# A change to a kernel

A Trainium2 kernel in raw Bass. Each change is traced through the code before it is run; then its result is given, and at the end why.

## The inputs

The reference program's inputs, by name, type and shape:

~~~text
x: float32 [2, 256, 512]
ctx_4096: float32 [2, 512, 512]
L0_attn_norm_w: float32 [512]
L0_attn_in_proj_w: float32 [18560, 512]
L0_attn_conv_w: float32 [10240, 4]
L0_attn_conv_b: float32 [10240]
L0_attn_dt_bias: float32 [128]
L0_attn_A_log: float32 [128]
L0_attn_Dp: float32 [128]
L0_attn_gnorm_w: float32 [8192]
L0_attn_out_proj_w: float32 [512, 8192]
L0_xattn_x1_scale: float32 [1]
L0_xattn_x1_zp: float32 [1]
L0_xattn_x2_scale: float32 [1]
L0_xattn_x2_zp: float32 [1]
L0_ffn_up: float32 [16, 32, 128]
L0_ffn_down: float32 [16, 128, 32]
L0_ffn_perm: int32 [512]
~~~

## The kernel

This version passes the check below. Parts that the changes do not touch are left out, as marked.

~~~python
from contextlib import ExitStack
import concourse.bass as bass
from concourse import mybir
F32 = mybir.dt.float32
F32R = mybir.dt.float32r
BF16 = mybir.dt.bfloat16
I32 = mybir.dt.int32
ALU = mybir.AluOpType
ACT = mybir.ActivationFunctionType
P = 128
BATCH, SEQ, D = 2, 256, 512
TOK = BATCH * SEQ
TT = TOK // P
DK = D // P
GROUPS, HEADS, HD = 8, 128, 64
# ... lines 16 to 18 left out
CT = GC // P
STEPS = GROUPS * CT
TAPS = 4
PAR = TAPS + 1
NIN = 2 + 2 * CT
NCONV = 2 + CT
LEAD = 1
LEAD_CONV = 2
EARLY = 6
EPS = 1e-5
W_RING, RAW_RING = 6, 6
WO_RING, RAWO_RING = 4, 2
E_RING = 4
MASKED = -1e30
CTX = 512
# ... lines 34 to 40 stand in the diff
FIRST_LOADED, FIRST_CAST = 14, 13
def wait(eng, sem, value):
# ... lines 43 to 47 left out
def is_last(n):
    return isinstance(n, int) and n == GROUPS - 1
# ... lines 50 to 55 left out
def step_tiles(n, t):
# ... lines 57 to 61 left out
    back = (n, ("g", t - 1)) if t else (n - 1, ("g", CT - 1))
# ... lines 63 to 94 left out
def lagged(n, t, lag):
    return (n, t - lag) if t >= lag else (n - 1, t - lag + CT)
# ... lines 97 to 102 stand in the diff
        def psum(name, shape):
            return ctx.enter_context(nc.psum_tensor(name, shape, F32))
        def sem(name):
            return ctx.enter_context(nc.semaphore(name))
        res = sb("res", [P, TT, D])
        h_hi = sb("h_hi", [P, DK, TOK], F32R)
        h_lo = sb("h_lo", [P, DK, TOK], F32R)
        raw = sb("raw", [P, RAW_RING, DK * P])
        w_hi = sb("w_hi", [P, W_RING, DK * P], F32R)
        w_lo = sb("w_lo", [P, W_RING, DK * P], F32R)
        rawo = sb("rawo", [P, RAWO_RING, D])
        wo_hi = sb("wo_hi", [P, WO_RING, D], F32R)
        wo_lo = sb("wo_lo", [P, WO_RING, D], F32R)
# ... lines 116 to 124 left out
        z_hi = sb("z_hi", [P, 4, TOK], F32R)
        z_lo = sb("z_lo", [P, 4, TOK], F32R)
        sq = sb("sq", [P, TOK])
        sqsum = sb("sqsum", [P, TOK])
        ident_b = sb("ident_b", [P, P], BF16)
        ident = sb("ident", [P, P])
        ones = sb("ones", [P, 1])
# ... lines 132 to 145 left out
        half = sb("half", [P, 2, TT])
        stats = sb("stats", [P, TT, 6])
        mv = sb("mv", [P, TT, 2])
        rstd = sb("rstd", [P, TT])
# ... lines 150 to 153 left out
        qs = sb("qs", [P, 4])
        qd = sb("qd", [P, 8])
# ... lines 156 to 170 stand in the diff
        ps_y = psum("ps_y", [P, 512])
        ps_t = psum("ps_t", [P, 512])
# ... lines 173 to 176 left out
        s_raw = [sem(f"raw_loaded{i}") for i in range(RAW_RING)]
# ... lines 178 to 183 left out
        s_olo = sem("wo_lo_done")
# ... lines 185 to 187 left out
        s_taps = sem("taps_done")
# ... lines 189 to 191 left out
        s_gate = sem("gate_done")
        s_t = sem("turn_ready")
        s_tf = sem("turn_free")
# ... lines 195 to 201 left out
        s_z1 = sem("y_free")
        s_z = sem("z_done")
        s_zhi = sem("z_hi_done")
        s_zlo = sem("z_lo_done")
        s_sq = sem("square_done")
        s_sqs = sem("square_sum_done")
        s_ss = sem("token_sum_ready")
        s_ms = sem("mean_square_done")
        s_r = sem("rms_done")
        s_ou = sem("wo_used")
        s_oin = sem("out_half_ready")
        s_of = sem("out_added")
# ... lines 214 to 216 left out
        s_v = sem("vector_step")
# ... lines 218 to 234 left out
        s_perm = sem("perm_loaded")
        s_pk = sem("perm_kept")
# ... lines 237 to 240 left out
        s_q2 = sem("context_quantised")
        s_ffw = sem("ffn_loaded")
        s_tp = sem("take_put_ready")
        s_uph = sem("up_hi_done")
        s_upl = sem("up_lo_done")
        s_cq = sem("q2_sums_ready")
        s_cr = sem("q2_sums_kept")
        s_ev = sem("variance_ready")
# ... lines 249 to 276 stand in the diff
        sp_e, sp_w, sp_v, sp_a = (gate[:, i, :] for i in range(4))
        sp_c, sp_l = e_flat[:, 4, :], e_flat[:, 5, :]
        dt_h, acs = z[:, 0, :], z[:, 1, :]
        one_row, sp_r, r1 = sq[:, :], sqsum[:, :], e_flat[:, 6, :]
        perm_row_i = perm_row[:, :].bitcast(I32)
        wdt_raw = rawo[:, 0, :]
        dt_slot = WO_RING - 1
        e1 = e_flat[:, 0:TT, :]
        q1 = e_flat[:, 4:6, :].rearrange("p a n -> p (a n)").bitcast(BF16).rearrange("p (t d) -> p t d", t=TT)
# ... lines 286 to 298 stand in the diff
            return ps_o[:, t, :]
        def feature_bank(k):
            return (ps_in[:, 0, :], ps_in[:, 1, :], ps_y[:, :], ps_t[:, :])[k]
# ... lines 302 to 324 left out
        def _(sp):
# ... lines 326 to 379 left out
            sp.wait_ge(s_acs, 16 * 3)
            load_rows(0, 0)
            sp.wait_ge(s_rows[0], 16)
            load_rows(0, 1)
            load_first(12, 13)
            sp.wait_ge(s_rows[1], 16)
# ... lines 386 to 395 left out
            sp.dma_start(perm_row_i, perm.partition_broadcast(P)).then_inc(s_perm, 16)
            sp.dma_start(perm_col_i[:, :], perm_by_part).then_inc(s_perm, 16)
# ... lines 398 to 400 left out
                step(GROUPS - 1, t)
            load_out(GROUPS - 1, CT - 1)
# ... lines 403 to 418 stand in the diff
            pool.affine_select(out=sel[:, :], in_=sel[:, :], compare_op=ALU.is_ge, fill=0.0, base=0,
                               pattern=[[1, P]], channel_multiplier=-HD).then_inc(s_pp, 1)
# ... lines 421 to 427 left out
            for k, two in enumerate((slice(0, 2), slice(2, 4))):
                pool.wait_ge(s_var, 2 * k + 2)
                pool.tensor_tensor(rstds[:, :, two], rstds[:, :, two], half[:, :, two], ALU.pow).then_inc(s_rst, 1)
            pool.wait_ge(s_pa, 1)
            pool.wait_ge(s_nt, TT)
            pool.tensor_tensor(wo_lo[:, dt_slot, :], wdt_raw, wo_hi[:, dt_slot, :].bitcast(F32),
                               ALU.subtract).then_inc(s_dtw, 1)
            def split(j, slot):
                pool.wait_ge(s_hi, j + 1)
                wait(pool, s_in, j - W_RING + 1)
                pool.tensor_tensor(w_lo[:, slot, :], raw[:, slot, :], w_hi[:, slot, :].bitcast(F32),
                                   ALU.subtract).then_inc(s_lo, 1)
# ... lines 440 to 510 left out
            last_m = GROUPS - 1
# ... lines 512 to 514 left out
            split_out(last_m, CT - 2)
            add_square(last_m, CT - 2)
            split_out(last_m, CT - 1)
# ... lines 518 to 526 stand in the diff
                act.wait_ge(s_raw[slot], loaded)
                wait(act, s_in, j - W_RING + 1)
                act.activation(w_hi[:, slot, :], raw[:, slot, :], ACT.Copy).then_inc(s_hi, 1)
            def cast_in(n, tile):
                cast(tile_index(n, tile), w_slot(n, tile), raw_count(n, tile))
            def cast_out(m, q):
                act.wait_ge(s_rawo[q % RAWO_RING], (CT // RAWO_RING * 16) * m + 16 * (q // RAWO_RING + 1))
                wait(act, s_ou, CT * m + q - WO_RING + 1)
                act.activation(wo_hi[:, q % WO_RING, :], rawo[:, q % RAWO_RING, :], ACT.Copy).then_inc(s_ohi, 1)
            def tap0(n, tile):
# ... lines 537 to 539 left out
                if tile[0] == "h":
                    wait(act, s_z1, CT * n + tile[1] - 3)
                else:
                    act.wait_ge(s_sc, 2 * n + 2)
                at = param_slot(tile) * PAR
                act.activation(conv_dst(tile), in_bank(n, tile), ACT.Identity, scale=curc[:, at + 3:at + 4],
                               bias=curc[:, at + 4:at + 5]).then_inc(s_tap0, 1)
            def tanh_of(c, order, dst):
                act.wait_ge(s_taps, c + 1)
# ... lines 549 to 552 left out
            def tap0_first(tile):
                act.wait_ge(s_in, tile_index(0, tile) + 1)
                par, at = conv_par_of(tile)
                act.activation(conv_dst(tile), in_bank(0, tile), ACT.Identity, scale=par[:, at + 3:at + 4],
                               bias=par[:, at + 4:at + 5]).then_inc(s_tap0, 1)
            def gate_tanh(m, q):
                act.wait_ge(s_in, tile_index(m, ("g", q)) + 1)
                wait(act, s_gate, CT * m + q)
                act.activation(gth[:, :], in_bank(m, ("g", q)), ACT.Tanh, scale=0.5).then_inc(s_gth, 1)
            def exps(m, q):
# ... lines 563 to 566 left out
                for late in (0, 1):
                    for hh in range(2):
                        for b in range(BATCH):
                            h = 2 * q + hh
                            a = e[:, q % E_RING, hh, 2, b, :] if late else e[:, q % E_RING, hh, 0:2, b, :]
                            last = act.activation(a, a, ACT.Exp, bias=nag[:, 2 * b + late, h:h + 1])
                    last.then_inc(s_exp, 1)
            def start_residual(k):
# ... lines 575 to 591 stand in the diff
                act.activation(craw[:, c % C_RING, :], craw[:, c % C_RING, :], ACT.Relu, scale=qd[:, 1:2], bias=qs[:, 3:4])\
                   .then_inc(s_cs, 1)
            def context_keep(c):
                act.wait_ge(s_cc, c + 1)
                act.activation(q2[:, c, :], craw[:, c % C_RING, :], ACT.Identity, bias=offset[:, :]).then_inc(s_q2, 1)
            def dt_softplus():
                act.wait_ge(s_dt, 1)
                act.activation(sp_a, ps_y[:, :], ACT.Abs, bias=hcol[:, 0:1]).then_inc(s_dta, 1)
                act.wait_ge(s_dta, 1)
                act.activation(sp_e, sp_a, ACT.Exp, scale=-1.0).then_inc(s_dta, 1)
                act.wait_ge(s_dta, 2)
                act.activation(sp_l, sp_e, ACT.Ln, bias=1.0).then_inc(s_dta, 1)
                act.wait_ge(s_dta, 3)
                act.activation(sp_r, sp_l, ACT.Exp, scale=-1.0).then_inc(s_dta, 1)
# ... lines 606 to 612 left out
            def scores_kept():
                act.wait_ge(s_sc, 1)
                src = ps_t[:, :].rearrange("p (b k i) -> p b k i", b=BATCH, k=2)
# ... lines 616 to 619 left out
                act.activation(gm[:, 2, :, :].rearrange("p b i -> p (b i)"), ps_y[:, 0:BATCH * P], ACT.Copy,
                               scale=0.25).then_inc(s_gm, 1)
# ... lines 622 to 695 left out
            last_m = GROUPS - 1
            gate_tanh(last_m, CT - 2)
            exps(last_m, CT - 1)
            context_keep(CT - 1)
            cast_out(last_m, CT - 2)
# ... lines 701 to 707 stand in the diff
            act.preload_act_table(ACT.Gelu)
            def norm_scale(t):
# ... lines 710 to 734 stand in the diff
        @block.vector
        def _(dve):
            chain = [0]
            def step_of(ins):
                chain[0] += 1
                ins.then_inc(s_v, 1)
                dve.wait_ge(s_v, chain[0])
# ... lines 742 to 744 left out
            for k, pair in enumerate(((0, 1), (2, 3))):
                two = slice(pair[0], pair[1] + 1)
                for t in pair:
                    dve.wait_ge(s_x[t], 16)
                    dve.bn_stats(stats[:, t, :], res[:, t, :]).then_inc(s_v, 1)
                for t in pair:
                    dve.wait_ge(s_v, 4 * k + 2)
                    dve.bn_aggr(mv[:, t, :], stats[:, t, :]).then_inc(s_v, 1)
                dve.wait_ge(s_v, 4 * k + 4)
                dve.tensor_scalar(rstds[:, 0, two], mv[:, two, 1], EPS, None, ALU.add).then_inc(s_var, 1)
# ... lines 755 to 792 left out
            def skip_params():
                dve.wait_ge(s_skip, 1)
                step_of(dve.tensor_scalar(skipgn[:, :, 0:CT], ps_t[:, 0:GROUPS * CT]
                                          .rearrange("p (g t) -> p g t", g=GROUPS), 0.5, None, ALU.mult))
# ... lines 797 to 803 stand in the diff
                for k in range(2):
                    dve.reciprocal(qd[:, k:k + 1], qs[:, 2 * k:2 * k + 1])
                    dve.tensor_scalar(qd[:, 2 + k:3 + k], qs[:, 2 * k + 1:2 * k + 2], -128.0, None, ALU.add)
                step_of(dve.tensor_tensor(qd[:, 4:5], qs[:, 0:1], qs[:, 2:3], ALU.mult))
# ... lines 808 to 814 stand in the diff
            def context_round(c):
                dve.wait_ge(s_cs, c + 1)
                dve.tensor_scalar(craw[:, c % C_RING, :], craw[:, c % C_RING, :], 255.0, MAGIC, ALU.min, ALU.add)\
                   .then_inc(s_cc, 1)
# ... lines 819 to 829 stand in the diff
                y = dst.rearrange("p (b s) -> p b s", b=BATCH)
                src = bank.rearrange("p (b s) -> p b s", b=BATCH)
# ... lines 832 to 837 left out
                last.then_inc(s_taps, 1)
            def silu_of(c, order, dst):
                dve.wait_ge(s_cth, c + 1)
                dve.scalar_tensor_tensor(dst, th[:, order % 2, :], 1.0, dst, ALU.add, ALU.mult).then_inc(s_conv, 1)
# ... lines 842 to 845 left out
            def gated(m, q):
                dve.wait_ge(s_gth, CT * m + q + 1)
                dve.scalar_tensor_tensor(gate[:, q % 4, :], gth[:, :], 1.0, in_bank(m, ("g", q)), ALU.add, ALU.mult)\
                   .then_inc(s_gate, 1)
# ... lines 850 to 914 left out
            def add_output(t):
                dve.scalar_tensor_tensor(res[:, t, :], out_bank(t), rgrp[:, t:t + 1], res[:, t, :],
                                         ALU.mult, ALU.add).then_inc(s_of, 1)
# ... lines 918 to 993 left out
            last_m = GROUPS - 1
# ... lines 995 to 997 left out
            decays_diagonal(last_m, CT - 1)
            skip_and_gate(last_m, CT - 2)
            gated(last_m, CT - 1)
# ... lines 1001 to 1092 stand in the diff
                (lh, ll), (rh, rl) = lhs, rhs
                pe.matmul(dst, lh, rh, start=first, stop=False)
                pe.matmul(dst, lh, rl, start=False, stop=False)
                return pe.matmul(dst, ll, rh, start=False, stop=last)
# ... lines 1097 to 1105 left out
            for k in range(DK):
                pe.wait_ge(s_nlo, k + 1)
                cols = slice(k * P, (k + 1) * P)
# ... lines 1109 to 1113 left out
            pe.matmul(ps_t[:, 0:GROUPS * CT], sel[:, :], d2[:, :], start=True, stop=True).then_inc(s_skip, 1)
            def project_tile(j, slot, bank):
                pe.wait_ge(s_lo, j + 1)
                for k in range(DK):
                    cols = slice(k * P, (k + 1) * P)
# ... lines 1119 to 1157 left out
            def scores(n):
# ... lines 1159 to 1169 left out
                for b in range(BATCH):
                    at = b * SEQ + P
# ... lines 1172 to 1174 left out
            def outputs(m, q):
                u = CT * m + q
                pe.wait_ge(s_tf, u + 1)
                pe.wait_ge(s_ma, u + 1)
                pe.wait_ge(s_mb, u + 1)
                wait(pe, s_z1, u)
                if q == 0:
                    pe.wait_ge(s_gm, 2 * m + 2)
                for b in range(BATCH):
                    at = b * SEQ
# ... lines 1185 to 1195 left out
            def token_sums(m):
                pe.wait_ge(s_tf, CT * (m + 1) + 2)
                pe.wait_ge(s_sqs, (CT - 1) * (m + 1))
                for t in range(TT):
# ... lines 1200 to 1214 stand in the diff
                pe.wait_ge(s_olo, u + 1)
                if is_first(m) and q == 0:
                    pe.wait_ge(s_taps, conv_index(0, ("h", 2)) + 1)
                    pe.wait_ge(s_gate, 1)
                for t in range(TT):
                    cols = slice(t * P, (t + 1) * P)
                    if q == 0:
# ... lines 1222 to 1230 stand in the diff
                turn(*lagged(n, t, 1))
                outputs(*lagged(n, t, 2))
                for tile in tiles[1:]:
# ... lines 1234 to 1262 left out
            last_m = GROUPS - 1
            turn(last_m, CT - 1)
            outputs(last_m, CT - 2)
# ... lines 1266 to 1294 stand in the diff
                    at = k * 2 * P + (t % 2) * P
# ... lines 1296 to 1333 stand in the diff
                wait(pe, s_gl, i - 1)
                for w, p in ((up_hi, p_hi), (up_hi, p_lo), (up_lo, p_hi)):
                    for j in heads:
                        r = slice(FD * j, FD * (j + 1))
                        last = pe.matmul(ps_o[:, j, :], w[r, k, :], p[r, k, :], start=(w is up_hi and p is p_hi),
                                         stop=(w is up_lo), skip_group_check=True)
                last.then_inc(s_up, 1)
            def down_product(k):
                pe.wait_ge(s_gl, 2 * k + 2)
                for h in range(4 * k, 4 * k + 4):
# ... lines 1344 to 1368 stand in the diff
    w = np.asarray(i["L0_attn_in_proj_w"])
    bcn = GROUPS * P
    def tiles(rows):
# ... lines 1372 to 1410 left out
def kernel(**inputs):
# ... lines 1412 to 1415 left out
    laid = lay_out(np, inputs)
    arrays, args = {}, []
    for name in _INS:
# ... lines 1419 to 1425 stand in the diff
~~~

## The check

Each version is built for the chip and then run in the instruction-level simulator with its race detector on. The run must end, and the outputs must be finite and agree with the reference within bounds. A version can fail by a data race, a semaphore race, a deadlock, NaN or inf, wrong values, a read of memory that it has not written, or a refusal by the build. The simulator fills memory that was never written with NaN and refuses most reads of bytes that still belong to an earlier tile.

## Change 1, to the kernel above

~~~diff
--- before.py
+++ after.py
@@ -34,7 +34,7 @@
 C_RING = 4
 FH, FD, FM = 16, 32, 128
 WARM = 16
-WARM_A, WARM_B = 18, 20
+WARM_B = 14
 MAGIC = 1.5 * 2.0 ** 23
 B_STEP, C_STEP = 4, 6
 FIRST_STEPS = 4
@@ -97,6 +97,7 @@
 def decoder_layer(nc, x, ctx_in, w_in, w_dt, w_out, conv_first, conv_par, norm_w, dt_bias, a_log, d_skip,
                   gnorm, quant, up, down, perm, perm_by_part, out):
     acs_dram = nc.dram_tensor("acs_rows", [HEADS, 3, BATCH, P], F32, kind="Internal").ap()
+    x2_dram = nc.dram_tensor("x2_rows", [D, TOK], F32, kind="Internal").ap()
     with ExitStack() as ctx:
         def sb(name, shape, dt=F32):
             return ctx.enter_context(nc.sbuf_tensor(name, shape, dt))
@@ -156,15 +157,16 @@
         qa = sb("qa", [P, TT])
         qb = sb("qb", [P, TT])
         rowq = sb("rowq", [P, TT])
+        rowsum = sb("rowsum", [P, TT])
+        shift = sb("shift", [P, TT])
         ones_b = sb("ones_b", [P, P], BF16)
         perm_row = sb("perm_row", [P, D])
         iota_row = sb("iota_row", [P, D])
         perm_col_i = sb("perm_col_i", [P, DK], I32)
-        perm_col = sb("perm_col", [P, DK])
         dcol = sb("dcol", [P, DK])
         craw = sb("craw", [P, C_RING, D])
         offset = sb("offset", [P, 1])
-        negrow = sb("negrow", [1, P])
+        zero_point = sb("zero_point", [P, P])
         q2 = sb("q2", [P, BATCH * DK, D], BF16)
         ps_in = psum("ps_in", [P, 2, 512])
         ps_o = psum("ps_o", [P, TT, 512])
@@ -249,28 +251,31 @@
         s_ep = sem("rstd_ready")
         s_aff = sem("quant_scales")
         s_x1 = sem("norm_scaled")
+        s_rn = sem("norm_rounded")
         s_q1 = sem("norm_quantised")
         s_q1t = sem("q1_turned")
         s_q1a = sem("q1T_kept_scalar")
         s_q1v = sem("q1T_kept_vector")
         s_late = sem("residual_finished")
-        s_rs = sem("q1_sums_ready")
         s_rq = sem("row_terms_ready")
         s_pr = sem("product_ready")
-        s_px = sem("row_terms_added")
-        s_f = sem("features")
+        s_px = sem("product_added")
+        s_lnm = sem("layernorm_terms")
+        s_f = sem("features_scalar")
+        s_fv = sem("features_vector")
+        s_xt = sem("residual_turned")
+        s_xk = sem("residual_turned_kept")
+        s_xs = sem("residual_rows_stored")
+        s_xg = sem("residual_rows_gathered")
         s_ft = sem("features_turned")
         s_fhi = sem("features_hi")
         s_flo = sem("features_lo")
         s_p = sem("features_permuted")
-        s_phi = sem("permuted_hi")
         s_plo = sem("permuted_lo")
         s_up = sem("up_ready")
         s_gl = sem("gelu_done")
         s_dn = sem("down_ready")
-        s_dlo = sem("down_split")
-        s_fin = sem("ffn_ready")
-        s_store = sem("out_tile_ready")
+        s_store = sem("out_rows_ready")
         s_out = sem("out_stored")
         e_flat = e[:, :, :, :, :, :].rearrange("p s h k b i -> p (s h k b i)").rearrange("p (a n) -> p a n", n=TOK)
         v = gate
@@ -286,13 +291,14 @@
         q1T = e_flat[:, 6:8, :].rearrange("p a n -> p (a n)").bitcast(BF16)\
             .rearrange("p (b k n) -> p b k n", b=BATCH, k=DK)
         take = w_hi[:, 0:DK, :]
-        put = w_lo[:, 0:DK, :]
         up_raw = raw[:, 0, :].rearrange("p (k m) -> p k m", k=DK)
         down_sb = raw[:, 1, :].rearrange("p (h d) -> p h d", h=FH)
         up_hi, up_lo = (w[:, DK, :].rearrange("p (k m) -> p k m", k=DK) for w in (w_hi, w_lo))
         colrow = craw[0:1, 0:BATCH, :]
         f_hi, f_lo = h_hi, h_lo
         p_hi, p_lo = z_hi, z_lo
+        x2_turned = [raw[:, RAW_RING - DK + k, :] for k in range(DK)]
+        x2_rows = [rawo[:, 0, :], rawo[:, 1, :], z[:, 0, :], z[:, 1, :]]
         gel = [gate[:, i:i + 2, :] for i in (0, 2)] + [hid[:, i:i + 2, :] for i in (0, 2)] + \
             [e_flat[:, i:i + 2, :] for i in (4, 6, 8)] + [bc[:, :, :]]
         def out_bank(t):
@@ -403,16 +409,17 @@
             sp.wait_ge(s_lo, NIN * GROUPS)
             sp.dma_start(raw[:, 0, :], up).then_inc(s_ffw, 16)
             sp.dma_start(raw[:, 1, :], down).then_inc(s_ffw, 16)
-            for t in range(TT):
-                sp.wait_ge(s_store, t + 1)
-                sp.dma_start(out[t * P:(t + 1) * P, :], res[:, t, :]).then_inc(s_out, 16)
-            sp.wait_ge(s_out, 16 * TT)
+            for k in range(DK):
+                sp.wait_ge(s_xk, k + 1)
+                sp.dma_start(x2_dram[k * P:(k + 1) * P, :], x2_turned[k]).then_inc(s_xs, 16)
+            sp.wait_ge(s_out, 16 * DK)
         @block.gpsimd
         def _(pool):
             pool.memset(offset[:, :], -(MAGIC + 128.0))
             pool.memset(half[:, :, :], -0.5).then_inc(s_pp, 1)
             pool.memset(ident[:, :], 0.0).then_inc(s_pp, 1)
             pool.memset(sel[:, :], 1.0).then_inc(s_pp, 1)
+            pool.memset(zero_point[:, :], 0.0)
             pool.wait_ge(s_pp, 3)
             pool.affine_select(out=ident[:, :], in_=ident[:, :], compare_op=ALU.not_equal, fill=1.0, base=0,
                                pattern=[[-1, P]], channel_multiplier=1).then_inc(s_pp, 1)
@@ -518,9 +525,24 @@
             group_rms(last_m)
             pool.wait_ge(s_uph, 1)
             pool.tensor_tensor(up_lo, up_raw, up_hi.bitcast(F32), ALU.subtract).then_inc(s_upl, 1)
-            for k, tiles in enumerate((slice(0, 2), slice(2, 4), slice(0, 2), slice(2, 4))):
+            def rstd_of(k, two):
                 pool.wait_ge(s_ev, k + 1)
-                pool.tensor_tensor(rstd[:, tiles], rstd[:, tiles], half[:, 0, tiles], ALU.pow).then_inc(s_ep, 1)
+                pool.tensor_tensor(rstd[:, two], rstd[:, two], half[:, 0, two], ALU.pow).then_inc(s_ep, 1)
+            front, back = slice(0, 2), slice(2, 4)
+            rstd_of(0, front)
+            rstd_of(1, back)
+            rstd_of(2, front)
+            rstd_of(3, back)
+            pool.wait_ge(s_perm, 32)
+            pool.wait_ge(s_xs, 16 * DK)
+            for k in range(DK):
+                pool.indirect_dma_start(x2_rows[k], None, x2_dram[:, :],
+                                        bass.IndirectOffsetOnAxis(ap=perm_col_i[:, k:k + 1], axis=0))\
+                    .then_inc(s_xg, 16)
+            for k in range(DK):
+                pool.wait_ge(s_store, k + 1)
+                pool.indirect_dma_start(out[:, :], bass.IndirectOffsetOnAxis(ap=perm_col_i[:, k:k + 1], axis=0),
+                                        x2_rows[k], None).then_inc(s_out, 16)
         @block.scalar
         def _(act):
             def cast(j, slot, loaded):
@@ -575,17 +597,22 @@
                 act.wait_ge(s_v, 2 * TT + 2)
                 act.activation(res[:, k, :], res[:, k, :], ACT.Identity, scale=resc[:, 0, k:k + 1],
                                bias=resc[:, 1, k:k + 1]).then_inc(s_res, 1)
-            def z_high_and_square(m, q):
+            def z_high(m, q):
                 u = CT * m + q
                 act.wait_ge(s_z, u + 1)
                 wait(act, s_ou, u - 3)
                 act.activation(z_hi[:, q % 4, :], z[:, q % 2, :], ACT.Copy,
                                scale=curs[:, CT + q:CT + q + 1]).then_inc(s_zhi, 1)
+            def square(m, q):
+                act.wait_ge(s_z, CT * m + q + 1)
                 if q == 0:
                     wait(act, s_ss, m)
                 else:
                     wait(act, s_sqs, (CT - 1) * m + q - 1)
                 act.activation(sqsum[:, :] if q == 0 else sq[:, :], z[:, q % 2, :], ACT.Square).then_inc(s_sq, 1)
+            def z_high_and_square(m, q):
+                z_high(m, q)
+                square(m, q)
             def context_scale(c):
                 act.wait_ge(s_ctx[c % C_RING], 16 * (c // C_RING + 1))
                 act.wait_ge(s_qd, 1)
@@ -701,7 +728,8 @@
             z_high_and_square(last_m, CT - 2)
             gate_tanh(last_m, CT - 1)
             cast_out(last_m, CT - 1)
-            z_high_and_square(last_m, CT - 1)
+            square(last_m, CT - 1)
+            z_high(last_m, CT - 1)
             act.wait_ge(s_ffw, 32)
             act.wait_ge(s_in, NIN * GROUPS)
             act.activation(up_hi, up_raw, ACT.Copy).then_inc(s_uph, 1)
@@ -710,25 +738,58 @@
                 act.wait_ge(s_aff, t // 2 + 1)
                 act.activation(e1[:, t, :], res[:, t, :], ACT.Relu, scale=qa[:, t:t + 1],
                                bias=qb[:, t:t + 1]).then_inc(s_x1, 1)
-            act.wait_ge(s_cq, 1)
-            act.activation(colrow, ps_in[0:1, :, :], ACT.Copy).then_inc(s_cr, 1)
-            for t in range(TT):
-                norm_scale(t)
+            def norm_keep(t):
+                act.wait_ge(s_rn, t + 1)
+                act.activation(q1[:, t, :], e1[:, t, :], ACT.Identity, bias=offset[:, :],
+                               accum_out=rowsum[:, t:t + 1]).then_inc(s_q1, 1)
+            def column_sums(b):
+                act.wait_ge(s_cq, b + 1)
+                act.activation(colrow[:, b, :], ps_in[0:1, b, :], ACT.Copy).then_inc(s_cr, 1)
+            def normalise(t):
+                act.wait_ge(s_lnm, t // 2 + 1)
+                act.activation(e1[:, t, :], res[:, t, :], ACT.Identity, scale=rstd[:, t:t + 1],
+                               bias=shift[:, t:t + 1]).then_inc(s_f, 1)
+            column_sums(0)
+            column_sums(1)
+            norm_scale(0)
+            norm_scale(1)
+            norm_keep(0)
+            norm_keep(1)
             act.wait_ge(s_q1t, 1)
-            act.activation(q1T[:, 0, :, :], ps_y[:, :].bitcast(BF16).rearrange("p (k n) -> p k n", k=DK), ACT.Copy)\
-               .then_inc(s_q1a, 1)
+            act.activation(q1T[:, 0, 0:2, :], ps_y[:, :].bitcast(BF16).rearrange("p (k n) -> p k n", k=DK)[:, 0:2, :],
+                           ACT.Copy).then_inc(s_q1a, 1)
+            norm_scale(2)
+            norm_scale(3)
+            norm_keep(2)
+            norm_keep(3)
             act.wait_ge(s_q1t, 2)
             act.activation(q1T[:, 1, 0:2, :], ps_t[:, :].bitcast(BF16).rearrange("p (k n) -> p k n", k=DK)[:, 0:2, :],
                            ACT.Copy).then_inc(s_q1a, 1)
+            act.activation(q1T[:, 1, 2:4, :],
+                           ps_in[:, 1, :].bitcast(BF16).rearrange("p (k n) -> p k n", k=DK)[:, 2:4, :],
+                           ACT.Copy).then_inc(s_q1a, 1)
+            def finish_residual(t):
+                act.wait_ge(s_rq, 1)
+                if t < TT - 1:
+                    act.wait_ge(s_f, t + 1)
+                else:
+                    act.wait_ge(s_fv, 1)
+                act.activation(res[:, t, :], res[:, t, :], ACT.Identity, bias=rowq[:, t:t + 1]).then_inc(s_late, 1)
+            normalise(0)
+            normalise(1)
+            finish_residual(0)
+            finish_residual(1)
+            normalise(2)
+            finish_residual(2)
             act.wait_ge(s_ft, 1)
+            act.activation(f_hi[:, 0, :], feature_bank(0), ACT.Copy).then_inc(s_fhi, 1)
+            act.activation(f_hi[:, 1, :], feature_bank(1), ACT.Copy).then_inc(s_fhi, 1)
+            finish_residual(3)
+            act.activation(f_hi[:, 2, :], feature_bank(2), ACT.Copy).then_inc(s_fhi, 1)
+            act.activation(f_hi[:, 3, :], feature_bank(3), ACT.Copy).then_inc(s_fhi, 1)
+            act.wait_ge(s_xt, 1)
             for k in range(DK):
-                act.activation(f_hi[:, k, :], feature_bank(k), ACT.Copy).then_inc(s_fhi, 1)
-            act.wait_ge(s_rq, 1)
-            for t in range(TT):
-                act.activation(res[:, t, :], res[:, t, :], ACT.Identity, bias=rowq[:, t:t + 1]).then_inc(s_late, 1)
-            for k in range(DK):
-                act.wait_ge(s_p, k + 1)
-                act.activation(p_hi[:, k, :], feature_bank(k), ACT.Copy).then_inc(s_phi, 1)
+                act.activation(x2_turned[k], out_bank(k), ACT.Copy).then_inc(s_xk, 1)
             for i in range(FH // 2):
                 act.wait_ge(s_up, i + 1)
                 act.activation(gel[i], up_banks(i), ACT.Gelu).then_inc(s_gl, 1)
@@ -797,7 +858,6 @@
             def perm_numbers():
                 dve.wait_ge(s_perm, 32)
                 dve.tensor_copy(perm_row[:, :], perm_row_i).then_inc(s_pk, 1)
-                dve.tensor_copy(perm_col[:, :], perm_col_i[:, :]).then_inc(s_pk, 1)
             def quant_steps():
                 dve.wait_ge(s_pp, 4)
                 dve.tensor_copy(ident_b[:, :], ident[:, :])
@@ -808,7 +868,7 @@
                 step_of(dve.tensor_scalar(qd[:, 5:6], qd[:, 2:3], -1.0, None, ALU.mult))
             def quant_terms():
                 dve.wait_ge(s_iota, 1)
-                dve.tensor_scalar(negrow[:, :], iota_row[0:1, 0:P], 0.0, qd[0:1, 5:6], ALU.mult, ALU.add)
+                dve.tensor_scalar(zero_point[0:1, :], iota_row[0:1, 0:P], 0.0, qd[0:1, 5:6], ALU.mult, ALU.add)
                 dve.tensor_scalar(qd[:, 6:7], qd[:, 2:3], float(D), None, ALU.mult)
                 dve.scalar_tensor_tensor(qd[:, 7:8], qd[:, 3:4], -1.0, qd[:, 4:5], ALU.mult, ALU.mult)\
                    .then_inc(s_qd, 1)
@@ -819,11 +879,9 @@
             def one_hot(k):
                 if k == 0:
                     dve.wait_ge(s_iota, 2)
-                    dve.wait_ge(s_pk, 2)
+                    dve.wait_ge(s_pk, 1)
                     dve.wait_ge(s_in, LEAD + NIN * GROUPS - 1)
                 dve.tensor_scalar(take[:, k, :], perm_row[:, :], dcol[:, k:k + 1], None, ALU.is_equal)\
-                   .then_inc(s_tp, 1)
-                dve.tensor_scalar(put[:, k, :], iota_row[:, :], perm_col[:, k:k + 1], None, ALU.is_equal)\
                    .then_inc(s_tp, 1)
             def taps_of(c, dst, bank, par, at):
                 dve.wait_ge(s_tap0, c + 1)
@@ -1001,92 +1059,89 @@
             z_low(last_m, CT - 2)
             skip_and_gate(last_m, CT - 1)
             z_low(last_m, CT - 1)
-            for k in range(DK):
-                one_hot(k)
             mean_square(last_m)
-            def variance(tiles):
+            dve.wait_ge(s_r, GROUPS)
+            def statistics(t):
+                dve.bn_stats(stats[:, t, :], res[:, t, :]).then_inc(s_v, 1)
+                chain[0] += 1
+            def add_attention(t):
+                dve.wait_ge(s_oin, t + 1)
+                add_output(t)
+                dve.wait_ge(s_of, TT * last_m + t + 1)
+                statistics(t)
+            def moments(two):
                 dve.wait_ge(s_v, chain[0])
-                for t in tiles:
+                for t in range(two.start, two.stop):
                     dve.bn_aggr(mv[:, t, :], stats[:, t, :]).then_inc(s_v, 1)
                 chain[0] += 2
                 dve.wait_ge(s_v, chain[0])
-                two = slice(tiles[0], tiles[0] + 2)
                 dve.tensor_scalar(rstd[:, two], mv[:, two, 1], EPS, None, ALU.add).then_inc(s_ev, 1)
-            def statistics(t):
-                dve.bn_stats(stats[:, t, :], res[:, t, :]).then_inc(s_v, 1)
-                chain[0] += 1
-            def quant_scales(tiles):
-                two = slice(tiles[0], tiles[0] + 2)
+            def quant_scales(two):
+                dve.wait_ge(s_ep, 1 + two.start // 2)
                 step_of(dve.tensor_scalar(qa[:, two], rstd[:, two], qd[:, 0:1], None, ALU.mult))
                 step_of(dve.tensor_tensor(qb[:, two], mv[:, two, 0], qa[:, two], ALU.mult))
                 dve.tensor_scalar(qb[:, two], qb[:, two], -1.0, qs[:, 1:2], ALU.mult, ALU.add).then_inc(s_aff, 1)
+            def norm_terms(two):
+                dve.wait_ge(s_ep, 3 + two.start // 2)
+                dve.scalar_tensor_tensor(shift[:, two], mv[:, two, 0], -1.0, rstd[:, two], ALU.mult, ALU.mult)\
+                   .then_inc(s_lnm, 1)
             def round_norm(t):
                 dve.wait_ge(s_x1, t + 1)
-                step_of(dve.tensor_scalar(e1[:, t, :], e1[:, t, :], 255.0, MAGIC, ALU.min, ALU.add))
-                dve.tensor_scalar(q1[:, t, :], e1[:, t, :], -(MAGIC + 128.0), None, ALU.add).then_inc(s_q1, 1)
-            def normalise(t):
-                dve.wait_ge(s_ep, 3 + t // 2)
-                dve.tensor_scalar(e1[:, t, :], res[:, t, :], mv[:, t, 0:1], rstd[:, t:t + 1],
-                                  ALU.subtract, ALU.mult).then_inc(s_f, 1)
-            dve.wait_ge(s_r, GROUPS)
-            for pair in ((0, 1), (2, 3)):
-                for t in pair:
-                    if t < TT - 1:
-                        dve.wait_ge(s_oin, t + 1)
-                    else:
-                        dve.wait_ge(s_ou, STEPS)
-                    add_output(t)
-                dve.wait_ge(s_of, TT * last_m + pair[1] + 1)
-                for t in pair:
-                    statistics(t)
-                if 2 in pair:
-                    dve.wait_ge(s_ep, 1)
-                    quant_scales((0, 1))
-                variance(pair)
+                dve.tensor_scalar(e1[:, t, :], e1[:, t, :], 255.0, MAGIC, ALU.min, ALU.add).then_inc(s_rn, 1)
+            def add_product(t):
+                dve.wait_ge(s_pr, t + 1)
+                dve.scalar_tensor_tensor(res[:, t, :], out_bank(t), qd[:, 4:5], res[:, t, :],
+                                         ALU.mult, ALU.add).then_inc(s_px, 1)
+                dve.wait_ge(s_px, t + 1)
+                statistics(t)
+            front, back = slice(0, 2), slice(2, 4)
+            add_attention(0)
+            add_attention(1)
+            moments(front)
+            add_attention(2)
+            quant_scales(front)
+            dve.wait_ge(s_oin, 4)
+            add_output(3)
             round_norm(0)
+            dve.wait_ge(s_of, TT * GROUPS)
+            statistics(3)
             round_norm(1)
-            dve.wait_ge(s_ep, 2)
-            quant_scales((2, 3))
+            moments(back)
+            one_hot(0)
+            quant_scales(back)
+            dve.wait_ge(s_q1t, 1)
+            dve.tensor_copy(q1T[:, 0, 2:4, :], ps_y[:, :].bitcast(BF16).rearrange("p (k n) -> p k n", k=DK)[:, 2:4, :])\
+               .then_inc(s_q1v, 1)
             round_norm(2)
             round_norm(3)
-            dve.wait_ge(s_q1t, 2)
-            dve.tensor_copy(q1T[:, 1, 2:4, :], ps_in[:, 1, :].bitcast(BF16).rearrange("p (k n) -> p k n", k=DK)[:, 2:4, :])\
-               .then_inc(s_q1v, 1)
-            def add_product(t):
-                dve.wait_ge(s_pr, t + 1)
-                step_of(dve.scalar_tensor_tensor(res[:, t, :], out_bank(t), qd[:, 4:5], res[:, t, :],
-                                                 ALU.mult, ALU.add))
-                statistics(t)
+            one_hot(1)
             add_product(0)
             add_product(1)
-            variance((0, 1))
+            moments(front)
             add_product(2)
-            normalise(0)
-            normalise(1)
+            norm_terms(front)
+            dve.wait_ge(s_q1, TT)
+            dve.tensor_scalar(rowq[:, :], rowsum[:, :], qd[:, 6:7], qd[:, 7:8], ALU.subtract, ALU.mult)               .then_inc(s_rq, 1)
             add_product(3)
-            variance((2, 3))
-            dve.wait_ge(s_rs, 1)
-            dve.tensor_scalar(rowq[:, :], ps_y[:, 0:TT], qd[:, 6:7], qd[:, 7:8], ALU.subtract, ALU.mult)\
-               .then_inc(s_rq, 1)
-            normalise(2)
-            normalise(3)
+            moments(back)
+            one_hot(2)
+            one_hot(3)
+            norm_terms(back)
+            dve.tensor_scalar(e1[:, 3, :], res[:, 3, :], mv[:, 3, 0:1], rstd[:, 3:4],
+                              ALU.subtract, ALU.mult).then_inc(s_fv, 1)
             for k in range(DK):
                 dve.wait_ge(s_fhi, k + 1)
                 dve.tensor_tensor(f_lo[:, k, :], feature_bank(k), f_hi[:, k, :].bitcast(F32), ALU.subtract)\
                    .then_inc(s_flo, 1)
             for k in range(DK):
-                dve.wait_ge(s_phi, k + 1)
+                dve.wait_ge(s_p, k + 1)
+                step_of(dve.tensor_copy(p_hi[:, k, :], feature_bank(k)))
                 dve.tensor_tensor(p_lo[:, k, :], feature_bank(k), p_hi[:, k, :].bitcast(F32), ALU.subtract)\
                    .then_inc(s_plo, 1)
+            dve.wait_ge(s_xg, 16 * DK)
             for k in range(DK):
                 dve.wait_ge(s_dn, k + 1)
-                src = feature_bank(k)
-                step_of(dve.tensor_copy(f_hi[:, k, :], src))
-                dve.tensor_tensor(f_lo[:, k, :], src, f_hi[:, k, :].bitcast(F32), ALU.subtract).then_inc(s_dlo, 1)
-            for t in range(TT):
-                dve.wait_ge(s_fin, t + 1)
-                dve.wait_ge(s_late, t + 1)
-                dve.tensor_tensor(res[:, t, :], res[:, t, :], out_bank(t), ALU.add).then_inc(s_store, 1)
+                dve.tensor_tensor(x2_rows[k], x2_rows[k], feature_bank(k), ALU.add).then_inc(s_store, 1)
         @block.tensor
         def _(pe):
             def split3(dst, lhs, rhs, first, last):
@@ -1200,15 +1255,11 @@
                     last = pe.matmul(ps_t[:, t:t + 1], sqsum[:, t * P:(t + 1) * P], ones[:, :],
                                      start=True, stop=True)
                 last.then_inc(s_ss, 1)
-            def last_token_sums():
-                pe.wait_ge(s_tf, STEPS)
-                pe.wait_ge(s_sqs, (CT - 1) * GROUPS - 1)
-                pe.wait_ge(s_sq, STEPS)
+            def last_token_sums(part):
                 for t in range(TT):
-                    for part in (sqsum, sq):
-                        last = pe.matmul(ps_t[:, t:t + 1], part[:, t * P:(t + 1) * P], ones[:, :],
-                                         start=(part is sqsum), stop=(part is sq))
-                last.then_inc(s_ss, 1)
+                    last = pe.matmul(ps_t[:, t:t + 1], part[:, t * P:(t + 1) * P], ones[:, :],
+                                     start=(part is sqsum and t == 0), stop=(part is sq), skip_group_check=True)
+                return last
             def out_tile(m, q):
                 u = CT * m + q
                 pe.wait_ge(s_zlo, u + 1)
@@ -1222,9 +1273,11 @@
                         wait(pe, s_of, TT * m - TT + t + 1)
                     last = split3(out_bank(t), (z_hi[:, q % 4, cols], z_lo[:, q % 4, cols]),
                                   (wo_hi[:, q % WO_RING, :], wo_lo[:, q % WO_RING, :]), q == 0, q == CT - 1)
-                    if is_last(m) and q == CT - 1 and t < TT - 1:
-                        last.then_inc(s_oin, 1)
                 last.then_inc(s_ou, 1)
+            def last_out_part(q, t):
+                cols = slice(t * P, (t + 1) * P)
+                return split3(out_bank(t), (z_hi[:, q % 4, cols], z_lo[:, q % 4, cols]),
+                              (wo_hi[:, q % WO_RING, :], wo_lo[:, q % WO_RING, :]), False, q == CT - 1)
             def step(n, t):
                 tiles = step_tiles(n, t)
                 project(*tiles[0])
@@ -1266,29 +1319,28 @@
             project(last_m, ("g", CT - 1))
             outputs(last_m, CT - 1)
             out_tile(last_m, CT - 3)
-            out_tile(last_m, CT - 2)
-            last_token_sums()
-            out_tile(last_m, CT - 1)
+            pe.wait_ge(s_tf, STEPS)
+            pe.wait_ge(s_sqs, (CT - 1) * GROUPS - 1)
+            last_token_sums(sqsum)
+            pe.wait_ge(s_zlo, STEPS - 1)
+            pe.wait_ge(s_olo, STEPS - 1)
+            last_out_part(CT - 2, 0)
+            last_out_part(CT - 2, 1)
+            pe.wait_ge(s_sq, STEPS)
+            last_token_sums(sq).then_inc(s_ss, 1)
+            pe.wait_ge(s_zlo, STEPS)
+            pe.wait_ge(s_olo, STEPS)
+            last_out_part(CT - 1, 0).then_inc(s_oin, 1)
+            last_out_part(CT - 1, 1).then_inc(s_oin, 1)
+            for t in (2, 3):
+                last = last_out_part(CT - 2, t)
+                if t == 3:
+                    last.then_inc(s_ou, 1)
+                last_out_part(CT - 1, t).then_inc(s_oin, 1)
             def keep_busy(bank, count):
                 for _ in range(count):
                     pe.matmul(bank, ones_b[:, :], q2[:, 0, :], start=True, stop=True, skip_group_check=True)
-            pe.wait_ge(s_q2, BATCH * DK)
-            pe.wait_ge(s_taps, LEAD_CONV + NCONV * GROUPS - 2)
-            pe.wait_ge(s_gate, STEPS)
-            for b in range(BATCH):
-                for k in range(DK):
-                    last = pe.matmul(ps_in[0:1, b, :], ones_b[:, 0:1], q2[:, b * DK + k, :],
-                                     start=(k == 0), stop=(k == DK - 1))
-            last.then_inc(s_cq, 1)
-            pe.wait_ge(s_z1, STEPS)
-            keep_busy(ps_y[:, :], WARM_A)
-            pe.wait_ge(s_cr, 1)
-            pe.wait_ge(s_of, TT * GROUPS)
-            for t in range(TT):
-                pe.matmul(out_bank(t), negrow[:, :], colrow[:, t // 2, :], start=True, stop=False,
-                          skip_group_check=True)
-            pe.wait_ge(s_ms, GROUPS)
-            for t in range(TT):
+            def turn_q1(t):
                 pe.wait_ge(s_q1, t + 1)
                 for k in range(DK):
                     bank = (ps_y[:, :] if t < 2 else ps_t[:, :] if k < 2 else ps_in[:, 1, :]).bitcast(BF16)
@@ -1296,38 +1348,76 @@
                     last = pe.transpose(bank[:, at:at + P], q1[:, t, k * P:(k + 1) * P], ident_b[:, :])
                 if t % 2:
                     last.then_inc(s_q1t, 1)
-            for t in range(TT):
-                pe.wait_ge(s_q1a, t // 2 + 1)
-                if t // 2:
-                    pe.wait_ge(s_q1v, 1)
+            def rank_one(t):
+                pe.wait_ge(s_cr, t // 2 + 1)
+                pe.wait_ge(s_of, TT * (GROUPS - 1) + t + 1)
+                pe.matmul(out_bank(t), zero_point[:, :], craw[:, t // 2, :], start=True, stop=False,
+                          skip_group_check=True)
+            def product(t):
+                pe.wait_ge(s_q1a, 1 if t < 2 else 3)
+                pe.wait_ge(s_q1v, 1)
                 for k in range(DK):
                     last = pe.matmul(out_bank(t), q1T[:, t // 2, k, (t % 2) * P:(t % 2 + 1) * P],
                                      q2[:, (t // 2) * DK + k, :], start=False, stop=(k == DK - 1),
                                      skip_group_check=True)
                 last.then_inc(s_pr, 1)
-            for t in range(TT):
-                for k in range(DK):
-                    last = pe.matmul(ps_y[:, t:t + 1], q1T[:, t // 2, k, (t % 2) * P:(t % 2 + 1) * P],
-                                     ones_b[:, 0:1], start=(k == 0), stop=(k == DK - 1))
-            last.then_inc(s_rs, 1)
-            keep_busy(ps_in[:, 0, :], WARM_B)
-            for t in range(TT):
-                pe.wait_ge(s_f, t + 1)
-                if t == 0:
-                    pe.wait_ge(s_rq, 1)
+            def turn_features(t):
+                if t < TT - 1:
+                    pe.wait_ge(s_f, t + 1)
+                else:
+                    pe.wait_ge(s_fv, 1)
                 for k in range(DK):
                     last = pe.transpose(feature_bank(k)[:, t * P:(t + 1) * P], e1[:, t, k * P:(k + 1) * P],
                                         ident[:, :])
-            last.then_inc(s_ft, 1)
-            pe.wait_ge(s_tp, 2 * DK)
-            for k in range(DK):
+                return last
+            def turn_residual(t):
+                pe.wait_ge(s_late, t + 1)
+                for k in range(DK):
+                    last = pe.transpose(out_bank(k)[:, t * P:(t + 1) * P], res[:, t, k * P:(k + 1) * P], ident[:, :])
+                return last
+            pe.wait_ge(s_q2, BATCH * DK)
+            pe.wait_ge(s_taps, LEAD_CONV + NCONV * GROUPS - 2)
+            pe.wait_ge(s_gate, STEPS)
+            for b in range(BATCH):
+                for k in range(DK):
+                    last = pe.matmul(ps_in[:, b, :], ones_b[:, :], q2[:, b * DK + k, :],
+                                     start=(k == 0), stop=(k == DK - 1))
+                last.then_inc(s_cq, 1)
+            pe.wait_ge(s_z1, STEPS)
+            pe.wait_ge(s_ms, GROUPS)
+            rank_one(0)
+            rank_one(1)
+            turn_q1(0)
+            turn_q1(1)
+            rank_one(2)
+            rank_one(3)
+            product(0)
+            product(1)
+            turn_q1(2)
+            turn_q1(3)
+            product(2)
+            product(3)
+            keep_busy(ps_in[:, 0, :], WARM_B)
+            turn_features(0)
+            turn_features(1)
+            pe.wait_ge(s_px, TT)
+            turn_residual(0)
+            turn_residual(1)
+            turn_features(2)
+            turn_features(3).then_inc(s_ft, 1)
+            turn_residual(2)
+            pe.wait_ge(s_tp, DK)
+            def take_part(k, part):
                 for d in range(DK):
-                    pe.wait_ge(s_flo, max(k, d) + 1)
-                    for part in (f_hi, f_lo):
-                        last = pe.matmul(feature_bank(k), take[:, d, k * P:(k + 1) * P], part[:, d, :],
-                                         start=(d == 0 and part is f_hi), stop=(d == DK - 1 and part is f_lo),
-                                         skip_group_check=True)
-                last.then_inc(s_p, 1)
+                    pe.wait_ge(s_flo, max(k, d if part is f_lo else 0) + 1)
+                    pe.wait_ge(s_fhi, d + 1)
+                    last = pe.matmul(feature_bank(k), take[:, d, k * P:(k + 1) * P], part[:, d, :],
+                                     start=(d == 0 and part is f_hi), stop=(d == DK - 1 and part is f_lo),
+                                     skip_group_check=True)
+                return last
+            def take_features(k):
+                take_part(k, f_hi)
+                take_part(k, f_lo).then_inc(s_p, 1)
             def up_pair(i):
                 k, heads = i // 2, (2 * (i % 2), 2 * (i % 2) + 1)
                 pe.wait_ge(s_plo, k + 1)
@@ -1344,25 +1434,26 @@
                     last = pe.matmul(feature_bank(k)[FD * (h % 4):FD * (h % 4) + FD, :], down_sb[:, h, :],
                                      gel[h // 2][:, h % 2, :], start=True, stop=True, skip_group_check=True)
                 last.then_inc(s_dn, 1)
-            def put_back(k, t):
-                pe.wait_ge(s_dlo, k + 1)
-                for part in (f_hi, f_lo):
-                    last = pe.matmul(out_bank(t), part[:, k, t * P:(t + 1) * P], put[:, k, :],
-                                     start=(k == 0 and part is f_hi), stop=(k == DK - 1 and part is f_lo),
-                                     skip_group_check=True)
-                if k == DK - 1:
-                    last.then_inc(s_fin, 1)
+            take_part(0, f_hi)
+            turn_residual(3).then_inc(s_xt, 1)
+            take_part(0, f_lo).then_inc(s_p, 1)
+            take_features(1)
+            pe.wait_ge(s_xk, DK)
             pe.wait_ge(s_upl, 1)
             up_pair(0)
             up_pair(1)
-            for k in range(1, DK):
-                up_pair(2 * k)
-                up_pair(2 * k + 1)
-                down_product(k - 1)
-            down_product(DK - 1)
-            for k in range(DK):
-                for t in range(TT):
-                    put_back(k, t)
+            take_features(2)
+            up_pair(2)
+            up_pair(3)
+            take_features(3)
+            up_pair(4)
+            up_pair(5)
+            down_product(0)
+            down_product(1)
+            up_pair(6)
+            up_pair(7)
+            down_product(2)
+            down_product(3)
 _INS = ["x", "ctx", "w_in", "w_dt", "w_out", "conv_first", "conv_par", "norm_w", "dt_bias", "a_log", "d_skip",
         "gnorm", "quant", "up", "down", "perm", "perm_by_part"]
 def lay_out(np, i):
@@ -1419,7 +1510,7 @@
         a = np.ascontiguousarray(laid[name])
         arrays[f"in_{name}"] = a
         args.append(nc.dram_tensor(f"in_{name}", a.shape, mybir.dt.from_np(a.dtype), kind="ExternalInput").ap())
-    args.append(nc.dram_tensor("out_x", (TOK, D), F32, kind="ExternalOutput").ap())
+    args.append(nc.dram_tensor("out_x", (D, TOK), F32, kind="ExternalOutput").ap())
     decoder_layer(nc, *args)
     r = run_bass_kernel_spmd(nc, [arrays], core_ids=[0])
-    return r.results[0]["out_x"].reshape(BATCH, SEQ, D)
+    return np.ascontiguousarray(r.results[0]["out_x"].T).reshape(BATCH, SEQ, D)
~~~

### Trace

1. Hunks in order.
   - Constants: `WARM_A` goes, `WARM_B` becomes 14.
   - DRAM and SBUF: `x2_dram`, `rowsum`, `shift` and a [P, P] `zero_point` come in; `perm_col` and `negrow` go.
   - Semaphores: `s_rn`, `s_lnm`, `s_fv`, `s_xt`, `s_xk`, `s_xs`, `s_xg` are added; `s_rs`, `s_phi`, `s_dlo`, `s_fin` go.
   - Views: `put` goes; `x2_turned` lies over raw slots 2 to 5, `x2_rows` over rawo and z.
   - SP stores turned rows; Pool clears `zero_point`, gathers rows and scatters `out`.
   - ACT swaps the last square and z_hi, rounds into q1 with an accumulator, normalises tiles 0 to 2, turns the residual.
   - DVE is reordered and copies half of q1T batch 0.
   - PE splits the last output tiles, makes a K=128 rank-one term, interleaves transposes.
   - `out` becomes [D, TOK], transposed on the host.

2. Space: `zero_point` takes 512 bytes per partition, as the one-row `negrow` did; `rowsum` and `shift` add 16 each. This closes.

3. Does `zero_point[:, :]` times `craw[:, t // 2, :]` bring in unwritten rows? Pool clears all 128 rows, and DVE writes row 0 after `s_iota`, signalled later on Pool's queue. Craw slots 0 and 1 hold context rounds 4 and 5 in full. ACT replaces only row 0 through `colrow`. The other rows are finite and meet zeros. `rank_one(t)` waits on `s_cr` 1 or 2 and on `s_of` 28+t+1, so bank t of ps_o has been read. Closed.

4. Last output tiles. CT is 8 by the counts of the kernel, STEPS 64. `square(last_m, 7)` waits on `s_sqs` 55, the number PE also asks for; `z_high` waits on `s_ou` 60. `out_tile(last_m, 5)` brings `s_ou` to 62, so neither blocks. The token sums set `start` only at t=0 of sqsum, clearing the bank's bits once. Columns 1 to 3 then overwrite and the sq pass adds, as the Trainium skill's PSUM page describes. ps_o groups lie in other banks. `s_oin` rises for t = 0, 1, 2, 3 in order, and DVE asks for 1, 2, 3, 4. Closed.

5. Can the quantising chain stall? DVE adds tiles 0 and 1, Pool answers `s_ep` 1, `s_aff` 1 lets ACT scale 0 and 1. DVE rounds them (`s_rn` 2), ACT keeps them (`s_q1` 2), PE turns them (`s_q1t` 1). DVE issues `quant_scales(back)` before waiting on `s_q1t`, and ACT asks for `s_aff` 2 only after its q1T copy. `product(0)` has `s_q1a` 1 and `s_q1v` 1; `product(2)` has `s_q1a` 3. No cycle.

6. Is each `rowsum` column written before `rowq`? `norm_keep(t)` writes column t and DVE waits on `s_q1` 4. The kept value is MAGIC plus r minus (MAGIC + 128), so the sum matches what the removed ones-product formed. Closed.

7. Who reads the PSUM banks of the turned q1? `turn_q1(0)` and `turn_q1(1)` write all four k blocks into one bank: `bank = (ps_y[:, :] if t < 2 else ...)`, and the last transpose raises `s_q1t` to 1. ACT then does `act.wait_ge(s_q1t, 1)` and reads `ps_y` blocks 0:2 into `q1T[:, 0, 0:2, :]`. DVE also does `dve.wait_ge(s_q1t, 1)` and reads `ps_y` blocks 2:4 into `q1T[:, 0, 2:4, :]`.
   ps_y is [P, 512] fp32, exactly one 2 KiB bank. Both reads cover 128 partitions, so all four quadrants are shared, ACT in bytes 0 to 1023 and DVE in 1024 to 2047.

8. Does anything order those two reads? ACT's copy follows `norm_keep(1)`, DVE's follows `quant_scales(back)`. ACT's copy signals `s_q1a`, which DVE never waits on. DVE's copy signals `s_q1v`, read only by PE. Before DVE's copy its last waits on other engines are `s_ep` 2 and `s_q1t` 1, neither coming from ACT's copy. The next link from ACT is `s_x1` 3 in `round_norm(2)`, after DVE's copy. From DVE to ACT, the next links, `s_aff` 2 and `s_rn` 3, do not order the earlier ACT copy. So both may start on the same `s_q1t` step.
   The Trainium skill's PSUM page states that two different engines on one bank and quadrant collide even for two reads at disjoint columns, and that colliding readers return wrong data. The removed code read all of ps_y on ACT, and where both engines copied it used two banks: ps_t for ACT, `ps_in[:, 1, :]` for DVE. The split over banks survives for tiles 2 and 3, where ACT now reads both; batch 0 has none. This stays open as a bank conflict.

9. Residual path. ACT finishes tile t after `s_f` t+1 or `s_fv` 1, so normalising has read `res`. `turn_residual` follows `s_px` 4, so DVE has left ps_o. ACT copies after `s_xt`, and `up_pair(0)` waits on `s_xk` 4 before overwriting ps_o. Raw slots 2 to 5 are free: ACT passed `s_ffw` 32, which follows `s_lo` 144. Closed.

10. Feature path. `take_part(0, f_hi)` has `s_flo` 1 before overwriting bank 0, and ACT and DVE read feature banks one behind the other through `s_fhi`. `finish_residual(3)` needs `s_fv`, already implied by `s_ft`, so `s_fhi` 3 and 4 arrive. p_hi and p_lo are both on DVE. `down_product(0)` comes after `up_pair(5)`, which waited on `s_plo` 3. Closed.

11. Gather and scatter. Pool waits on `s_perm` 32 and `s_xs` 64 before reading `x2_dram`; DVE waits on `s_xg` 64, then `s_dn`; scatter k waits on `s_store` k+1; SP ends at `s_out` 64. Row perm[k] receives its residual plus the down product, as `put` arranged. z and rawo were last read before `s_zlo` and `s_olo` 64. Closed.

12. Weighing: arithmetic, counts and buffers hold, and no cycle appears. What stands is the pair of reads of ps_y by ACT and DVE, released by one semaphore step. The forecast is a PSUM bank conflict there. The doubt is whether the race detector counts read against read.

Verdict before the run: it fails with a data race (chance of passing: 32 in 100).

### Result

The version failed with a data race.

~~~text
PsumBankConflict: PSUM bank conflict (core 0): DVE READ(ps_y) and the earlier Activation READ(ps_y) both use PSUM bank 6, partitions 0-31, and nothing orders them: the earlier instruction is Activation instruction #1115 and engine DVE is only synchronized with Activation instructions through #1114.
Prior Instruction I-2356 : ACT Activation wait:S[q1_turned]>=1 out=[dt.bfloat16@e_set+6144:[[12288, 128], [1, 512]]] in=[dt.bfloat16@ps_y_set:[[1024, 128], [1, 512]], 0, 1, 0] func=ActivationFunctionType.Copy  update:S[q1T_kept_scalar]++1
Current Instruction I-3411 : DVE TensorCopy wait:S[q1_turned]>=1 out=[dt.bfloat16@e_set+6656:[[12288, 128], [1, 512]]] in=[dt.bfloat16@ps_y_set+512:[[1024, 128], [1, 512]]]  update:S[q1T_kept_vector]++1
~~~

## Trying a fix

Steps 7 and 8 found it: ACT #1115 and the DVE TensorCopy both read ps_y, bank 6, after `q1_turned` 1, while DVE knows ACT only through #1114. Batch 0 needs two banks, as batch 1 has; `ps_in[:, 0, :]` is free and keeps both copies parallel.

~~~diff
--- before.py
+++ after.py
@@ -1111,5 +1111,5 @@
             quant_scales(back)
             dve.wait_ge(s_q1t, 1)
-            dve.tensor_copy(q1T[:, 0, 2:4, :], ps_y[:, :].bitcast(BF16).rearrange("p (k n) -> p k n", k=DK)[:, 2:4, :])\
+            dve.tensor_copy(q1T[:, 0, 2:4, :], ps_in[:, 0, :].bitcast(BF16).rearrange("p (k n) -> p k n", k=DK)[:, 2:4, :])\
                .then_inc(s_q1v, 1)
             round_norm(2)
@@ -1344,5 +1344,5 @@
                 pe.wait_ge(s_q1, t + 1)
                 for k in range(DK):
-                    bank = (ps_y[:, :] if t < 2 else ps_t[:, :] if k < 2 else ps_in[:, 1, :]).bitcast(BF16)
+                    bank = (ps_in[:, t // 2, :] if k >= 2 else ps_y[:, :] if t < 2 else ps_t[:, :]).bitcast(BF16)
                     at = k * 2 * P + (t % 2) * P
                     last = pe.transpose(bank[:, at:at + P], q1[:, t, k * P:(k + 1) * P], ident_b[:, :])
~~~

ACT now reads ps_y and DVE reads the first ps_in bank. `rank_one(0)` waits on `s_cr` 1 before the transposes overwrite the column sums there, and `product(0)` waits on `s_q1v` 1 before `keep_busy` reuses that bank. Offsets and counts stay the same, and no wait is added, so no cycle arises. The remaining risk is a second fault hidden later, in the residual turning, the indirect DMAs or the feature path. Chance of passing: 77 in 100.

The patched version passed the check.

The run confirms that separate banks for the two batch 0 copies pass the check; the patched version was not run on a chip. The patch cures the fault, adds no wait and gives up no part of the change. Both hunks belong together and were tested only as a pair. "Batch 0 needs two banks" is too strong: making one copy wait on the other would also order the reads, at the price of their overlap.

## Why change 1 failed

The deciding rule comes from the PSUM page of the Trainium skill: accesses by two engines to one bank and quadrant collide when they run at the same time, ScalarE read with VectorE read at disjoint columns included. Here nothing kept the two copies apart. Before the change ACT copied all of batch 0 alone. The page reports `PSUM_COLLISION` and mostly wrong data for colliding reads, so on a chip the copies could return wrong data when they overlap.

The trace in hindsight. Steps 7 and 8 decided it, with the same two copies, the same bank and the same missing link that the message names. Step 3's "signalled later on Pool's queue" rested on left-out lines, since the `s_iota` increment is not printed. Step 1 gave ACT two jobs that belong elsewhere: DVE rounds in `round_norm` and ACT only removes the offset in `norm_keep`, and PE turns the residual while ACT copies the turned tiles out of ps_o. Neither slip touched the verdict. Step 12's doubt, "whether the race detector counts read against read", is settled: it does. The patched version keeps the token sums, feature path, residual path, and gather and scatter of steps 4, 9, 10 and 11 unchanged, and passes with them in the simulator.

To carry over. When a PSUM copy is split between ScalarE and VectorE, check that the halves lie in different banks or quadrants, or that one copy waits on the other, directly or through a chain of waits. The same check applies to any two accesses by different engines to one PSUM bank and quadrant, TensorE writes included. Disjoint columns and a shared start semaphore order nothing, even for two reads.
